# A change to a kernel

A Trainium2 kernel in raw Bass. Each change is traced through the code before it is run; then its result is given, and at the end why.

## The inputs

The reference program's inputs, by name, type and shape:

~~~text
x: float32 [4, 32, 128]
ctx_1024: float32 [4, 512, 128]
L0_xattn_Wq_c: float32 [128, 128]
L0_xattn_bq_c: float32 [128]
L0_xattn_Wk_s: float32 [128, 128]
L0_xattn_bk_s: float32 [128]
L0_xattn_Wv_s: float32 [128, 128]
L0_xattn_bv_s: float32 [128]
L0_xattn_Wq_s: float32 [128, 128]
L0_xattn_bq_s: float32 [128]
L0_xattn_Wk_c: float32 [128, 128]
L0_xattn_bk_c: float32 [128]
L0_xattn_Wv_c: float32 [128, 128]
L0_xattn_bv_c: float32 [128]
L0_xattn_Wg: float32 [128, 256]
L0_xattn_bg: float32 [128]
L0_attn_wq1: float32 [16, 128, 8]
L0_attn_wk1: float32 [16, 128, 8]
L0_attn_wq2: float32 [16, 128, 8]
L0_attn_wk2: float32 [16, 128, 8]
L0_attn_wv: float32 [16, 128, 8]
L0_attn_ln_gamma: float32 [128]
L0_attn_ln_beta: float32 [128]
L0_attn_lamb: float32 []
L0_ffn_ln_w: float32 [128]
L0_ffn_Wg: float32 [128, 8]
L0_ffn_bg: float32 [8]
L0_ffn_W1a: float32 [8, 128, 512]
L0_ffn_b1a: float32 [8, 512]
L0_ffn_W1b: float32 [8, 128, 512]
L0_ffn_b1b: float32 [8, 512]
L0_ffn_W2: float32 [8, 512, 128]
L0_ffn_b2: float32 [8, 128]
L1_xattn_Wq: float32 [128, 128]
L1_xattn_bq: float32 [128]
L1_xattn_Wk: float32 [128, 128]
L1_xattn_bk: float32 [128]
L1_xattn_Wv: float32 [128, 128]
L1_xattn_bv: float32 [128]
L1_xattn_Wo: float32 [128, 128]
L1_xattn_bo: float32 [128]
L1_attn_W_query: float32 [128, 128]
L1_attn_W_key: float32 [128, 128]
L1_attn_W_value: float32 [128, 128]
L1_attn_W_proj: float32 [128, 128]
L1_attn_b_proj: float32 [128]
L1_ffn_up: float32 [8, 256, 128]
L1_ffn_gate: float32 [8, 256, 128]
L1_ffn_down: float32 [8, 128, 256]
L1_ffn_router: float32 [8, 128]
L1_ffn_w_up_s: float32 [256, 128]
L1_ffn_w_gate_s: float32 [256, 128]
L1_ffn_w_down_s: float32 [128, 256]
~~~

## The kernel

This version passes the check below. Parts that the changes do not touch are left out, as marked.

~~~python
from contextlib import ExitStack
import numpy as np
import concourse.bass as bass
from concourse import mybir
F32 = mybir.dt.float32
U32 = mybir.dt.uint32
ALU = mybir.AluOpType
ACT = mybir.ActivationFunctionType
AX = mybir.AxisListType.X
P = 128
B, L, D = 4, 32, 128
NCTX = 512
KC = NCTX // P
H, DH = 16, 8
NJ, HL = 4, 4
QW = D // NJ
E0N, F0 = 8, 512
FC0 = F0 // P
E1N, F1 = 8, 256
FC1 = F1 // P
R = NCTX // L
LO = R // 2 - 1
EPS = 1e-5
RMS_EPS = float(np.finfo(np.float32).eps)
SC0 = float(D) ** -0.5
SCH = float(DH) ** -0.5
(C_BQC, C_BKS, C_BVS, C_BQS, C_BKC, C_BVC, C_BG, C_LNW, C_BQ1, C_BK1, C_BV1) = range(11)
C_B1A = 11
C_B1B = C_B1A + E0N * FC0
N_COLS = C_B1B + E0N * FC0
R_GAMMA, R_BETA, R_BO, R_BPROJ, R_BG, R_LAMB = 0, D, 2 * D, 3 * D, 4 * D, 4 * D + E0N
N_ROWS = R_LAMB + 1
K_ID = 0
K_MF = K_ID + P
K_MQ = K_MF + HL
K_SEL = K_MQ + NJ
K_IOTA = K_SEL + L
K_ALIBI = K_IOTA + E0N
K_MH = K_ALIBI + NJ * L
N_CONST = K_MH + H
MASKED = -1e30
N = dict(start=9, y1=1, qc=2, qp=2, b_s2=2, s2=0, b_p0=1, p0=2, b_pc=0, pc=2, b_s2c=0, b_c2s=0, c2s=1, b_g=5, g=1, b_o0=4, o0=3, y2=1, b_v1=0, v1=0, b_s1=2, s1=0, b_e1=0, e1=2, a1=10, y3=1, b_x=10, b_y4=3, ux=1, ax=0, un=2, ox=5, y5=1, v3=1, s3=3, a3=1, o3=8, y6=1)
def shape_constants():
    k = np.zeros((P, N_CONST), np.float32)
    p = np.arange(P)
    k[:, K_ID:K_ID + P] = np.eye(P)
    k[:, K_MF:K_MF + HL] = (p[:, None] // DH) % HL == np.arange(HL)
    k[:, K_MQ:K_MQ + NJ] = p[:, None] // QW == np.arange(NJ)
    k[:, K_SEL:K_SEL + L] = p[:, None] % L == np.arange(L)
    k[:, K_IOTA:K_IOTA + E0N] = np.arange(E0N)
    k[:, K_MH:K_MH + H] = (p[:, None] // DH == np.arange(H)) * np.float32(SCH)
    slopes = np.float32(2.0) ** (np.float32(-8.0) * np.arange(1, H + 1, dtype=np.float32) / np.float32(H))
    for j in range(NJ):
        for hl in range(HL):
            t = np.arange(L, dtype=np.float32)
            bias = slopes[j * HL + hl] * (t[None, :] - t[:, None])
            bias[t[None, :] > t[:, None]] = MASKED
            k[hl * L:(hl + 1) * L, K_ALIBI + j * L:K_ALIBI + (j + 1) * L] = bias
    return k
def build(nc, A, out):
    with ExitStack() as ctx:
        def sb(name, shape, dt=F32):
            return ctx.enter_context(nc.sbuf_tensor(name, shape, dt))
        class Sems(dict):
            def __missing__(self, name):
                self[name] = ctx.enter_context(nc.semaphore(name))
                return self[name]
        s = Sems()
        x0 = sb("x0", [P, D])
        con = sb("con", [P, N_CONST])
        col = sb("col", [P, N_COLS])
        row = sb("row", [P, N_ROWS])
        w0 = sb("w0", [P, 8, D])
        w1 = sb("w1", [P, 5, D])
        w2 = sb("w2", [P, 8, D])
        wr = sb("wr", [P, 2, E0N])
        b2 = sb("b2", [E0N, D])
        ctxT = sb("ctxT", [P, B * NCTX])
        ctxN = sb("ctxN", [P, B * KC, D])
        wab = sb("wab", [P, E0N, 2, F0])
        wdn = sb("wdn", [P, E0N, FC0, D])
        wgu = sb("wgu", [P, E1N + 1, 2, F1])
        wdo = sb("wdo", [P, E1N + 1, FC1, D])
        ident = con[:, K_ID:K_ID + P]
        mask_f = con[:, K_MF:K_MF + HL]
        mask_q = con[:, K_MQ:K_MQ + NJ]
        sel = con[:, K_SEL:K_SEL + L]
        iota = con[:, K_IOTA:K_IOTA + E0N]
        alibi = con[:, K_ALIBI:K_ALIBI + NJ * L]
        mask_h = con[:, K_MH:K_MH + H]
        def cv(i):
            return col[:, i:i + 1]
        xeT = [t[:, k * NCTX:(k + 1) * NCTX] for t in (ctxN[:].rearrange("p c k -> p (c k)"), ctxT[:]) for k in range(NJ)]
        qbx = [wab[:, b // 2, b % 2].rearrange("p (h t) -> p h t", t=L) for b in range(B)]
        half = sb("half", [P, 1])
        blank = sb("blank", [P, P])
        warm = sb("warm", [P, 1])
        st6 = sb("st6", [P, 6, 6])
        mv = sb("mv", [P, 6, 2])
        ve = sb("ve", [P, 8])
# ... lines 101 to 104 left out
        qcT = sb("qcT", [P, P])
        kcT = sb("kcT", [P, P])
        vc = sb("vc", [P, D])
        qpT = sb("qpT", [P, P])
        qbk = sb("qbk", [P, 1])
        qsT = sb("qsT", [P, 2, P])
        m0 = sb("m0", [P, 4])
        e0 = sb("e0", [P, NCTX])
        p0T = sb("p0T", [P, KC, P])
        pcN = sb("pcN", [P, P])
        pcT = sb("pcT", [P, P])
        c2sT = sb("c2sT", [P, P])
        s2 = sb("s2", [P, 2, L])
        e2 = sb("e2", [P, 2, L])
        p2 = sb("p2", [P, 2, L])
# ... lines 120 to 136 left out
        rc = sb("rc", [P, 2, B * NJ])
        sm3 = sb("sm3", [P, B * NJ])
        mask2 = sb("mask2", [P, HL])
        rm = sb("rm", [P, 2, B, NJ, HL])
        um = sb("um", [P, 2, B, D])
        gl = sb("gl", [P, D])
        xb = sb("xb", [P, D])
        oml = sb("oml", [P, 1])
        tz = sb("tz", [P, D])
        qb3, kb3, ex3, eT3, rm3, um3 = qb[:, 0], kb[:, 0], ex[:, 0], eT[:, 0], rm[:, 0], um[:, 0]
        mx3, rc3 = mx[:, 0], rc[:, 0]
        aT3 = sb("aT3", [P, P])
        kx = sb("kx", [P, B, NCTX])
        vx = sb("vx", [P, B, KC, D])
        qxT = sb("qxT", [P, P])
        nmx = sb("nmx", [P, B * NJ])
        xe = sb("xe", [P, 3, NCTX])
        smx = sb("smx", [P, B * NJ])
        rx = sb("rx", [P, B, NJ])
        uxT = sb("uxT", [P, 2, P])
        rmx = sb("rmx", [P, B, NJ, HL])
        umx = sb("umx", [P, B, D])
        aTx = sb("aTx", [P, P])
        lg = sb("lg", [P, 2, E0N])
        top = sb("top", [P, 2, 8])
        idx = sb("idx", [P, 2, 8], U32)
        idf = sb("idf", [P, 2, 8])
        tw = sb("tw", [P, 6])
        oh = sb("oh", [P, 4, E0N])
        weT = sb("weT", [E0N, P])
        sa = sb("sa", [P, 4, P])
        hT = sb("hT", [P, 2, FC0, P])
        acc = sb("acc", [P, 2, D])
        sa1 = sb("sa1", [P, 3, FC1, P])
        hT1 = sb("hT1", [P, 3, FC1, P])
        acc1 = sb("acc1", [P, 2, D])
        PS = ctx.enter_context(nc.psum_tensor("PS", [P, 8, 512], F32))
        def bs(h):
            return slice(2 * h, 2 * h + 2)
        def gs(h):
            return slice(2 * h * NJ, (2 * h + 2) * NJ)
        T_BANK = (4, 5, 6, 4)
        U_BANK = (0, 1, 5, 7)
        def ab_banks(e, f):
            return (e % 2, 2 + e % 2) if e < E0N - 1 or f < FC0 // 2 else (6, 7)
        def ab_ready(e, f):
            return e + 1 if e < E0N - 1 or f < FC0 // 2 else e + 2
        def bg_bank(u):
            return 2 + u % 2 if u < B else u - B
        block = ctx.enter_context(nc.Block())
        @block.sync
        def _(sp):
            sp.dma_start(x0[:], A["x"]).then_inc(s["x_in"], 16)
            sp.dma_start(con[:], A["con"]).then_inc(s["con_in"], 16)
            sp.dma_start(w0[:, 0:2], A["w0"][:, 0:2]).then_inc(s["w0_in"], 16)
            sp.dma_start(col[:], A["col"]).then_inc(s["col_in"], 16)
            sp.dma_start(ctxT[:], A["ctxT"]).then_inc(s["ctxT_in"], 16)
            sp.dma_start(w0[:, 2:8], A["w0"][:, 2:8]).then_inc(s["w0_rest_in"], 16)
            sp.dma_start(w2[:], A["w2"]).then_inc(s["w2_in"], 16)
            sp.dma_start(ctxN[:], A["ctxN"]).then_inc(s["ctxN_in"], 16)
            sp.dma_start(w1[:], A["w1"]).then_inc(s["w1_in"], 16)
            sp.dma_start(row[:], A["row"].partition_broadcast(P)).then_inc(s["row_in"], 16)
            sp.dma_start(wr[:], A["wr"]).then_inc(s["wr_in"], 16)
            sp.dma_start(b2[:], A["b2"]).then_inc(s["b2_in"], 16)
            for e in range(0, E0N, 2):
                sp.dma_start(wab[:, e:e + 2], A["wab"][:, e:e + 2]).then_inc(s[f"wab{e}_in"], 16)
                sp.dma_start(wdn[:, e:e + 2], A["wdn"][:, e:e + 2]).then_inc(s[f"wdn{e}_in"], 16)
            sp.dma_start(wgu[:], A["wgu"]).then_inc(s["wgu_in"], 16)
            sp.dma_start(wdo[:], A["wdo"]).then_inc(s["wdo_in"], 16)
            sp.wait_ge(s["x"], 5)
            sp.dma_start(out, xs[6][:]).then_inc(s["out_done"], 16)
            sp.wait_ge(s["out_done"], 16)
        @block.gpsimd
        def _(g):
            g.memset(blank[:], 0.0).then_inc(s["blank"], 1)
            g.memset(half[:], -0.5).then_inc(s["half"], 1)
            for tile in (kb, vb):
                last = g.memset(tile[:], 0.0)
            last.then_inc(s["zeros"], 1)
            g.wait_ge(s["half"], 1)
            def rsqrt(k):
                g.wait_ge(s["var"], k + 1)
                g.tensor_tensor(rs[:, k:k + 1], ve[:, k:k + 1], half[:], ALU.pow).then_inc(s["rstd"], 1)
            rsqrt(0)
            rsqrt(1)
            rsqrt(2)
            rsqrt(3)
            rsqrt(4)
            g.wait_ge(s["qxT"], 1)
            for b in range(1, B):
                g.tensor_tensor(qbx[b], qxT[:, b * L:(b + 1) * L].unsqueeze(1).broadcast_to([P, H, L]),
                                mask_h.unsqueeze(2).broadcast_to([P, H, L]), ALU.mult).then_inc(s["qbx"], 1)
            rsqrt(5)
            rsqrt(6)
        @block.vector
        def _(v):
            steps = [0]
            def step():
                steps[0] += 1
                return steps[0]
            def layernorm(k, n):
                src = xs[n]
                v.bn_stats(st6[:, n, :], src[:]).then_inc(s["v_step"], 1)
                v.wait_ge(s["v_step"], step())
                v.bn_aggr(mv[:, n, :], st6[:, n, :]).then_inc(s["v_step"], 1)
                v.wait_ge(s["v_step"], step())
                v.tensor_scalar(ve[:, k:k + 1], mv[:, n, 1:2], EPS, None, ALU.add).then_inc(s["var"], 1)
                v.wait_ge(s["rstd"], k + 1)
                if n:
                    v.wait_ge(s["yN_turned"], n)
                v.tensor_scalar(yN[:], src[:], mv[:, n, 0:1], rs[:, k:k + 1], ALU.subtract, ALU.mult).then_inc(s["yN"], 1)
            v.wait_ge(s["x_in"], 16)
            layernorm(0, 0)
            v.wait_ge(s["yN_turned"], 1)
            v.tensor_copy(yT[:], PS[:, 7, 0:P]).then_inc(s["yT"], 1)
            v.wait_ge(s["col_in"], 16)
            v.wait_ge(s["qc_mm"], 1)
            v.tensor_scalar(qcT[:], PS[:, 7, 0:P], cv(C_BQC), SC0, ALU.add, ALU.mult).then_inc(s["qcT"], 1)
            v.wait_ge(s["qp_mm"], 1)
            v.tensor_copy(qpT[:], PS[:, 7, 0:P]).then_inc(s["qpT"], 1)
            v.tensor_copy(qbk[:], PS[:, 7, P:P + 1]).then_inc(s["qbk"], 1)
            v.tensor_scalar(hbg[:], cv(C_BG), 0.5, None, ALU.mult).then_inc(s["hbg"], 1)
            v.wait_ge(s["zeros"], 1)
            v.tensor_copy(vb[:, :, D:D + NJ], mask_q.unsqueeze(1).broadcast_to([P, B, NJ])).then_inc(s["vb_ones"], 1)
            v.wait_ge(s["s0_mm"], 1)
            v.tensor_reduce(m0[:, 0:1], PS[:, 0, :], AX, ALU.max, negate=True).then_inc(s["v_step"], 1)
            v.wait_ge(s["v_step"], step())
            v.wait_ge(s["qbk"], 1)
            v.scalar_tensor_tensor(m0[:, 1:2], m0[:, 0:1], qbk[:, 0:1], qbk[:], ALU.subtract, ALU.add).then_inc(s["m0b"], 1)
            v.wait_ge(s["s2_mm"], 1)
            sc2 = PS[:, 5, 256:256 + 2 * L].rearrange("p (r s) -> p r s", r=2)
            v.tensor_reduce(m2[:, 0:2], sc2, AX, ALU.max).then_inc(s["v_step"], 1)
            v.wait_ge(s["v_step"], step())
            v.tensor_tensor(s2[:], sc2, m2[:, 0:2].unsqueeze(2).broadcast_to([P, 2, L]), ALU.subtract).then_inc(s["s2"], 1)
            v.wait_ge(s["e0"], 1)
            v.reciprocal(m0[:, 3:4], m0[:, 2:3]).then_inc(s["r0"], 1)
            v.wait_ge(s["e2"], 1)
            v.tensor_reduce(m2[:, 2:4], e2[:], AX, ALU.add).then_inc(s["v_step"], 1)
            v.wait_ge(s["v_step"], step())
            v.reciprocal(m2[:, 4:6], m2[:, 2:4]).then_inc(s["v_step"], 1)
            v.wait_ge(s["v_step"], step())
            v.tensor_tensor(p2[:], e2[:], m2[:, 4:6].unsqueeze(2).broadcast_to([P, 2, L]), ALU.mult).then_inc(s["p2"], 1)
            v.wait_ge(s["p0_turned"], 1)
            v.tensor_copy(p0T[:, 0:2, :], PS[:, 4, 0:2 * P].rearrange("p (c k) -> p c k", c=2)).then_inc(s["p0T_a"], 1)
            v.wait_ge(s["p2"], 1)
            v.tensor_tensor(pa[:], p2[:, 0, :], p2[:, 1, :], ALU.add).then_inc(s["v_step"], 1)
            v.wait_ge(s["v_step"], step())
            v.transpose(paT[:], pa[:]).then_inc(s["v_step"], 1)
            v.wait_ge(s["v_step"], step())
            v.tensor_tensor(paBD[:].rearrange("p (b i) -> p b i", b=B), paT[:].unsqueeze(1).broadcast_to([P, B, L]),
                            mask_q.unsqueeze(2).broadcast_to([P, B, L]), ALU.mult).then_inc(s["paBD"], 1)
            v.wait_ge(s["pc_mm"], 1)
            v.wait_ge(s["r0"], 1)
            v.tensor_scalar(pcN[:], PS[:, 0, 0:P], m0[:, 3:4], None, ALU.mult).then_inc(s["pcN"], 1)
            v.wait_ge(s["pc_turned"], 1)
            v.tensor_copy(pcT[:], PS[:, 1, 0:P]).then_inc(s["pcT"], 1)
            v.wait_ge(s["s2c_mm"], 1)
            v.tensor_scalar(s2cT[:], PS[:, 5, 384:384 + P], 0.5, cv(C_BVC), ALU.mult, ALU.add).then_inc(s["s2cT"], 1)
            v.wait_ge(s["c2s_mm"], 1)
            v.tensor_scalar(c2sT[:], PS[:, 7, 0:P], cv(C_BVS), None, ALU.add).then_inc(s["c2sT"], 1)
            v.wait_ge(s["c2sT"], 1)
            v.wait_ge(s["s2cT"], 1)
            v.tensor_tensor(dif[:], c2sT[:], s2cT[:], ALU.subtract).then_inc(s["v_step"], 1)
            v.wait_ge(s["v_step"], step())
            v.scalar_tensor_tensor(base[:], dif[:], 0.5, s2cT[:], ALU.mult, ALU.add).then_inc(s["base"], 1)
            v.wait_ge(s["th"], 1)
            v.scalar_tensor_tensor(td[:], dif[:], 0.5, th[:], ALU.mult, ALU.mult).then_inc(s["v_step"], 1)
            v.wait_ge(s["v_step"], step())
            v.wait_ge(s["base"], 1)
            v.tensor_tensor(oT0[:], td[:], base[:], ALU.add).then_inc(s["oT0"], 1)
            v.wait_ge(s["o0_turned"], 1)
            v.tensor_tensor(xs[1][:], PS[:, 4, 0:P], x0[:], ALU.add).then_inc(s["x"], 1)
            v.wait_ge(s["x"], 1)
            layernorm(1, 1)
            v.wait_ge(s["yN_turned"], 2)
            v.tensor_copy(yT[:], PS[:, 7, 0:P]).then_inc(s["yT"], 1)
            def spread(dst, src):
                return v.tensor_tensor(dst, src.rearrange("p (b t) -> p b t", b=B).unsqueeze(2).broadcast_to([P, B, HL, L]),
                                       mask_f.unsqueeze(1).unsqueeze(3).broadcast_to([P, B, HL, L]), ALU.mult)
            def softmax_in(dst, peak, src):
                sc = src.rearrange("p (g s) -> p g s", s=L)
                v.tensor_reduce(peak, sc, AX, ALU.max).then_inc(s["v_step"], 1)
                v.wait_ge(s["v_step"], step())
                return v.tensor_tensor(dst.rearrange("p b (j s) -> p (b j) s", s=L), sc,
                                       peak.unsqueeze(2).broadcast_to([P, peak.shape[1], L]), ALU.subtract)
            def products(bank):
                return PS[:, bank, 0:2 * (D + NJ)].rearrange("p (b w) -> p b w", b=2)
            def normaliser(norm, inv, sums, mask):
                v.reciprocal(inv.rearrange("p (b j) -> p b j", b=2), sums).then_inc(s["v_step"], 1)
                v.wait_ge(s["v_step"], step())
                v.tensor_tensor(norm.rearrange("p b j h -> p (b j) h"), mask.unsqueeze(1).broadcast_to([P, 2 * NJ, HL]),
                                inv.unsqueeze(2).broadcast_to([P, 2 * NJ, HL]), ALU.mult).then_inc(s["v_step"], 1)
                return step()
            def blocks(dst, u, norm):
                return v.tensor_tensor(dst.rearrange("p b (g d) -> p b g d", d=DH), u[:, :, 0:D].rearrange("p b (g d) -> p b g d", d=DH),
                                       norm.rearrange("p b j h -> p b (j h)").unsqueeze(3).broadcast_to([P, 2, H, DH]),
                                       ALU.mult)
            v.wait_ge(s["q12_mm"], 1)
            spread(qb[:, 0], PS[:, 6, 0:P]).then_inc(s["qb"], 1)
            v.wait_ge(s["q12_mm"], 2)
            spread(qb[:, 1], PS[:, 7, 0:P]).then_inc(s["qb"], 1)
            v.wait_ge(s["row_in"], 16)
# ... lines 339 to 356 left out
            v.wait_ge(s["a1_mm"], 1)
            a1 = PS[:, 2, 0:D]
            v.bn_stats(st6[:, 5, :], a1).then_inc(s["v_step"], 1)
            v.wait_ge(s["v_step"], step())
            v.bn_aggr(mv[:, 5, :], st6[:, 5, :]).then_inc(s["v_step"], 1)
            v.wait_ge(s["v_step"], step())
            v.tensor_scalar(ve[:, 2:3], mv[:, 5, 1:2], EPS, None, ALU.add).then_inc(s["var"], 1)
            v.wait_ge(s["gl"], 1)
            v.scalar_tensor_tensor(tz[:], a1, mv[:, 5, 0:1], gl[:], ALU.subtract, ALU.mult).then_inc(s["v_step"], 1)
            v.wait_ge(s["v_step"], step())
            v.wait_ge(s["xb"], 1)
# ... lines 368 to 378 left out
            v.wait_ge(s["yN_turned"], 3)
            v.tensor_scalar(yT[:], PS[:, 7, 0:P], cv(C_LNW), None, ALU.mult).then_inc(s["yT"], 1)
            def route(n, bias):
                v.wait_ge(s["lg_mm"], n + 1)
                lgp = PS[:, 6, 0:E0N]
                if bias is None:
                    v.tensor_copy(lg[:, n], lgp).then_inc(s["lg"], 1)
                else:
                    v.tensor_tensor(lg[:, n], lgp, bias, ALU.add).then_inc(s["lg"], 1)
                v.wait_ge(s["lg"], n + 1)
                v.max(top[:, n], lg[:, n]).then_inc(s["v_step"], 1)
# ... lines 390 to 407 left out
            def gate0(e, f):
                n = e * FC0 + f
                v.wait_ge(s["ab_mm"], ab_ready(e, f))
                v.wait_ge(s["sa"], n + 1)
                if e >= 2 and f == 0:
                    v.wait_ge(s["y_mm"], e - 1)
                v.scalar_tensor_tensor(hT[:, e % 2, f], PS[:, ab_banks(e, f)[1], f * P:(f + 1) * P],
                                       cv(C_B1B + n), sa[:, n % 4], ALU.add, ALU.mult).then_inc(s["hT"], 1)
            def add0(e):
                v.wait_ge(s["y_mm"], e + 1)
                v.wait_ge(s["acc"], e + 1)
                v.scalar_tensor_tensor(acc[:, (e + 1) % 2] if e < E0N - 1 else xs[3][:],
                                       PS[:, 4 + e % 2, 0:D], oh[:, 2, e:e + 1], acc[:, e % 2],
                                       ALU.mult, ALU.add).then_inc(s["acc"], 1)
# ... lines 422 to 437 left out
            v.wait_ge(s["qx_mm"], 1)
            v.scalar_tensor_tensor(qbx[0], PS[:, 7, 0:L].unsqueeze(1).broadcast_to([P, H, L]), cv(C_BQ1),
                                   mask_h.unsqueeze(2).broadcast_to([P, H, L]), ALU.add, ALU.mult).then_inc(s["qbx0"], 1)
            v.tensor_scalar(qxT[:], PS[:, 7, 0:P], cv(C_BQ1), None, ALU.add).then_inc(s["qxT"], 1)
            def peak(n):
                v.wait_ge(s["sx_mm"], n + 1)
                v.tensor_reduce(nmx[:, n:n + 1], PS[:, n % NJ, :], AX, ALU.max, negate=True).then_inc(s["nmx"], 1)
            def turned(n):
                v.wait_ge(s["xe_turned"], n + 1)
                if n >= 2 * NJ:
                    v.wait_ge(s["ux_mm"], n // NJ - 1)
                w = slice(0, NCTX if n < B * NJ - 1 else NCTX // 2)
                v.tensor_copy(xeT[n % (2 * NJ)][:, w], PS[:, 5, w]).then_inc(s["xeT_odd"], 1)
            def own_a(b):
                v.wait_ge(s["ux_mm"], b + 1)
                v.tensor_copy(uxT[:, b % 2], PS[:, 6 + b % 2, 0:P]).then_inc(s["uxT"], 1)
                v.reciprocal(rx[:, b], smx[:, b * NJ:(b + 1) * NJ]).then_inc(s["v_step"], 1)
                v.wait_ge(s["v_step"], step())
                v.tensor_tensor(rmx[:, b], rx[:, b].unsqueeze(2).broadcast_to([P, NJ, HL]),
                                mask_q.unsqueeze(1).broadcast_to([P, NJ, HL]), ALU.mult).then_inc(s["rmx"], 1)
            def own_b(b):
                v.wait_ge(s["rmx"], b + 1)
                v.wait_ge(s["ux_turned"], b + 1)
                v.tensor_tensor(umx[:, b].rearrange("p (g d) -> p g d", d=DH),
                                PS[:, 6 + b % 2, P:2 * P].rearrange("p (g d) -> p g d", d=DH),
                                rmx[:, b].rearrange("p j h -> p (j h)").unsqueeze(2).broadcast_to([P, H, DH]),
                                ALU.mult).then_inc(s["umx"], 1)
            def own_c(b):
                v.wait_ge(s["ax_mm"], b + 1)
                v.tensor_scalar(aTx[:, b * L:(b + 1) * L], PS[:, 6 + b % 2, 2 * P:2 * P + L], cv(C_BV1), None, ALU.add).then_inc(s["aTx"], 1)
            v.tensor_tensor(tz[:], xs[3][:], row[:, R_BO:R_BO + D], ALU.add).then_inc(s["x3b"], 1)
            for n in range(B * NJ + 1):
# ... lines 470 to 500 left out
                v.wait_ge(s["v_step"], step())
                ready[h] = normaliser(rm3[:, bs(h)], rc3[:, gs(h)], sm3[:, gs(h)].rearrange("p (b j) -> p b j", b=2), mask_q)
            for h in range(2):
                v.wait_ge(s["u3_mm"], h + 1)
                v.wait_ge(s["v_step"], ready[h])
                blocks(um3[:, bs(h)], products(5 + h), rm3[:, bs(h)]).then_inc(s["um3"], 1)
            v.wait_ge(s["a3_mm"], 1)
            v.tensor_copy(aT3[:], PS[:, 4, 0:P]).then_inc(s["aT3"], 1)
            v.tensor_tensor(tz[:], xs[4][:], row[:, R_BPROJ:R_BPROJ + D], ALU.add).then_inc(s["v_step"], 1)
            v.wait_ge(s["v_step"], step())
            v.wait_ge(s["o3_mm"], 1)
            v.tensor_tensor(xs[5][:], PS[:, 7, 0:P], tz[:], ALU.add).then_inc(s["x"], 1)
            v.wait_ge(s["x"], 4)
            layernorm(6, 5)
            v.wait_ge(s["yN_turned"], 6)
            v.tensor_copy(yT[:], PS[:, 7, 0:P]).then_inc(s["yT"], 1)
            route(1, None)
            v.wait_ge(s["idf"], 2)
            v.tensor_scalar(oh[:, 3], iota, idf[:, 1, 0:1], None, ALU.is_equal).then_inc(s["oh3"], 1)
            for n in range(E1N + 2):
                if n <= E1N:
                    v.wait_ge(s["sa1"], n + 1)
                    if n >= 3:
                        v.wait_ge(s["y1_mm"], n - 2)
                    v.tensor_tensor(hT1[:, n % 3], PS[:, n % 4, 256:512].rearrange("p (f t) -> p f t", f=FC1),
                                    sa1[:, n % 3], ALU.mult).then_inc(s["hT1"], 1)
                if n >= 1:
                    k = n - 1
                    v.wait_ge(s["y1_mm"], k + 1)
                    src = PS[:, 4 + k % 2, 0:D]
                    if k == 0:
                        v.tensor_tensor(acc1[:, 0], src, xs[5][:], ALU.add).then_inc(s["acc1"], 1)
                    else:
                        v.wait_ge(s["acc1"], k)
                        v.wait_ge(s["oh3"], 1)
                        last = v.scalar_tensor_tensor(acc1[:, k % 2] if k < E1N else xs[6][:], src, oh[:, 3, k - 1:k],
                                                      acc1[:, (k - 1) % 2], ALU.mult, ALU.add)
                        last.then_inc(s["acc1"] if k < E1N else s["x"], 1)
        @block.scalar
        def _(a):
            def bg_out(u):
                a.wait_ge(s["bg_mm"], u + 1)
                src = PS[:, bg_bank(u), :]
                if u < B:
                    a.activation(kx[:, u], src, ACT.Identity, bias=cv(C_BK1)).then_inc(s["bg_out"], 1)
                else:
                    a.activation(vx[:, u - B].rearrange("p c k -> p (c k)"), src, ACT.Copy).then_inc(s["bg_out"], 1)
            values = vb[:, :, 0:D].rearrange("p b (j w) -> p b j w", j=NJ)
            def diagonal(dst, src):
                for q in range(NJ):
                    r = slice(q * QW, (q + 1) * QW)
                    last = a.activation(dst[r, :, q], src[r], ACT.Copy)
                return last
            a.wait_ge(s["half"], 1)
            a.activation(warm[:], half[:], ACT.Exp)
            a.wait_ge(s["col_in"], 16)
            a.wait_ge(s["kc_mm"], 1)
            a.activation(kcT[:], PS[:, 6, 0:P], ACT.Identity, bias=cv(C_BKC)).then_inc(s["kcT"], 1)
            a.wait_ge(s["qs_mm"], 1)
            a.activation(qsT[:].rearrange("p r t -> p (r t)"), PS[:, 4, 0:2 * P], ACT.Identity, bias=cv(C_BQS)).then_inc(s["qsT"], 1)
            a.wait_ge(s["m0b"], 1)
            a.activation(e0[:], PS[:, 0, :], ACT.Exp, bias=m0[:, 1:2], accum_out=m0[:, 2:3]).then_inc(s["e0"], 1)
            a.wait_ge(s["vc_mm"], 1)
            a.activation(vc[:], PS[:, 7, 0:P], ACT.Copy).then_inc(s["vc"], 1)
            a.wait_ge(s["s2"], 1)
            a.activation(e2[:], s2[:], ACT.Exp, scale=SC0).then_inc(s["e2"], 1)
            a.wait_ge(s["p0_turned"], 1)
            a.activation(p0T[:, 2:4, :], PS[:, 6, 0:2 * P].rearrange("p (c k) -> p c k", c=2), ACT.Copy).then_inc(s["p0T_b"], 1)
            a.wait_ge(s["g_mm"], 1)
            a.wait_ge(s["hbg"], 1)
            a.activation(th[:], PS[:, 6, 0:P], ACT.Tanh, bias=hbg[:, 0:1], scale=0.5).then_inc(s["th"], 1)
            for u in range(3):
                bg_out(u)
            a.wait_ge(s["zeros"], 1)
            for n in range(2):
                a.wait_ge(s["k12_mm"], n + 1)
                diagonal(kb[:, n], PS[:, 5 - n, 0:P].rearrange("p (b s) -> p b s", b=B)).then_inc(s["kb"], 1)
            a.wait_ge(s["v1_mm"], 1)
            diagonal(values, PS[:, 0, 0:P].rearrange("p (b w) -> p b w", b=B)).then_inc(s["vb"], 1)
            def exp1(k):
                n, h = divmod(k, 2)
                part = ex[:, n, bs(h)].rearrange("p b k -> p (b k)")
                a.wait_ge(s["ex1_sub"], k + 1)
                a.activation(part, part, ACT.Exp, scale=SCH).then_inc(s["ex1"], 1)
            def turned1(k):
                n, h = divmod(k, 2)
                a.wait_ge(s["e1_turned"], k + 1)
                a.activation(eT[:, n, bs(h)].rearrange("p b k -> p (b k)"), PS[:, T_BANK[k], 0:2 * P], ACT.Copy).then_inc(s["eT"], 1)
            exp1(0)
            for k in range(3):
                exp1(k + 1)
                turned1(k)
            turned1(3)
            bg_out(3)
            a.wait_ge(s["tw_d"], 1)
            a.activation(tw[:, 1:2], tw[:, 0:1], ACT.Exp).then_inc(s["tw_e"], 1)
            for e in range(E0N):
                for f in range(FC0):
                    n = e * FC0 + f
                    a.wait_ge(s["ab_mm"], ab_ready(e, f))
                    if n >= 4:
                        a.wait_ge(s["hT"], n - 3)
                    a.activation(sa[:, n % 4], PS[:, ab_banks(e, f)[0], f * P:(f + 1) * P], ACT.Silu, bias=cv(C_B1A + n)).then_inc(s["sa"], 1)
            def ex_tile(n):
                a.wait_ge(s["nmx"], n + 1)
                if n >= 3:
                    a.wait_ge(s["xe_turned"], n - 2)
                a.activation(xe[:, n % 3], PS[:, n % NJ, :], ACT.Exp, bias=nmx[:, n:n + 1],
                             accum_out=smx[:, n:n + 1]).then_inc(s["xe"], 1)
            def turned(n):
                a.wait_ge(s["xe_turned"], n + 1)
                if n >= 2 * NJ:
                    a.wait_ge(s["ux_mm"], n // NJ - 1)
                a.activation(xeT[n % (2 * NJ)], PS[:, 4, :], ACT.Copy).then_inc(s["xeT_even"], 1)
            for u in range(B, 2 * B):
                bg_out(u)
            for n in range(B * NJ + 1):
                if n < B * NJ:
                    ex_tile(n)
                if n % 2:
                    turned(n - 1)
            a.wait_ge(s["xe_turned"], B * NJ)
            half_tile = slice(NCTX // 2, NCTX)
            a.activation(xeT[2 * NJ - 1][:, half_tile], PS[:, 0, half_tile], ACT.Copy).then_inc(s["xeT_last"], 1)
            a.wait_ge(s["k3_mm"], 1)
            diagonal(kb3, PS[:, 5, 0:P].rearrange("p (b s) -> p b s", b=B)).then_inc(s["kb"], 1)
            a.wait_ge(s["v3_mm"], 1)
            diagonal(values, PS[:, 4, 0:P].rearrange("p (b w) -> p b w", b=B)).then_inc(s["vb3"], 1)
            for h in range(2):
                part = ex3[:, 2 * h:2 * h + 2].rearrange("p b k -> p (b k)")
                a.wait_ge(s["ex3_sub"], h + 1)
                a.activation(part, part, ACT.Exp, scale=SCH).then_inc(s["ex3"], 1)
            for h in range(2):
                a.wait_ge(s["e3_turned"], h + 1)
                a.activation(eT3[:, 2 * h:2 * h + 2].rearrange("p b k -> p (b k)"), PS[:, 2 + h, 0:2 * P], ACT.Copy).then_inc(s["eT3"], 1)
            for n in range(E1N + 1):
                a.wait_ge(s["gu_mm"], n + 1)
                if n >= 3:
                    a.wait_ge(s["hT1"], n - 2)
                a.activation(sa1[:, n % 3], PS[:, n % 4, 0:256].rearrange("p (f t) -> p f t", f=FC1), ACT.Silu).then_inc(s["sa1"], 1)
        @block.tensor
        def _(t):
            def mm(o, lhsT, rhs, start=True, stop=True):
                return t.matmul(o, lhsT, rhs, start=start, stop=stop, skip_group_check=True)
            def turn_y(n):
                t.wait_ge(s["yN"], n)
                t.transpose(PS[:, 7, 0:P], yN[:], ident).then_inc(s["yN_turned"], 1)
            def fill(bank, n):
                for _ in range(n):
                    mm(PS[:, bank, 0:P], blank[:], blank[:])
            piece = [0]
            def bg(n):
                for k in range(piece[0], piece[0] + n):
                    u, c = divmod(k, KC)
                    if k == 0:
                        t.wait_ge(s["w2_in"], 16)
                    if 2 <= u < B and c == 0:
                        t.wait_ge(s["bg_out"], u - 1)
                    part = ctxT[:, (u % B) * NCTX + c * P:(u % B) * NCTX + (c + 1) * P]
                    o = PS[:, bg_bank(u), c * P:(c + 1) * P]
                    last = mm(o, w2[:, 1], part) if u < B else mm(o, part, w2[:, 2])
                    if c == KC - 1:
                        last.then_inc(s["bg_mm"], 1)
                piece[0] += n
            t.wait_ge(s["blank"], 1)
            fill(1, N["start"])
            t.wait_ge(s["con_in"], 16)
            turn_y(1)
            fill(1, N["y1"])
            t.wait_ge(s["w0_in"], 16)
            t.wait_ge(s["yT"], 1)
            mm(PS[:, 7, 0:P], w0[:, 0], yT[:]).then_inc(s["qc_mm"], 1)
            fill(1, N["qc"])
            t.wait_ge(s["qcT"], 1)
            mm(PS[:, 7, 0:P], w0[:, 1], qcT[:])
            mm(PS[:, 7, P:P + 1], qcT[:], cv(C_BKS)).then_inc(s["qp_mm"], 1)
            fill(1, N["qp"])
            t.wait_ge(s["ctxT_in"], 16)
            t.wait_ge(s["qpT"], 1)
            for b in range(B):
                last = mm(PS[b * L:(b + 1) * L, 0, :], qpT[:, b * L:(b + 1) * L], ctxT[:, b * NCTX:(b + 1) * NCTX])
            last.then_inc(s["s0_mm"], 1)
            t.wait_ge(s["w0_rest_in"], 16)
            mm(PS[:, 6, 0:P], w0[:, 4], yT[:]).then_inc(s["kc_mm"], 1)
            near = ctxT[:].rearrange("c (b i r) -> c r b i", b=B, r=R)
            for r in range(2):
                last = mm(PS[:, 4, r * P:(r + 1) * P], w0[:, 3], near[:, LO + r])
            last.then_inc(s["qs_mm"], 1)
            t.wait_ge(s["qsT"], 1)
            t.wait_ge(s["kcT"], 1)
            for r in range(2):
                for b in range(B):
                    last = mm(PS[b * L:(b + 1) * L, 5, 256 + r * L:256 + (r + 1) * L],
                              qsT[:, r, b * L:(b + 1) * L], kcT[:, b * L:(b + 1) * L])
            last.then_inc(s["s2_mm"], 1)
            t.wait_ge(s["qbk"], 1)
            mm(PS[:, 7, 0:P], yT[:], w0[:, 5]).then_inc(s["vc_mm"], 1)
            bg(N["b_s2"])
            fill(1, N["s2"])
            t.wait_ge(s["e0"], 1)
            for c in range(KC):
                last = t.transpose(PS[:, 4 + 2 * (c // 2), (c % 2) * P:(c % 2 + 1) * P], e0[:, c * P:(c + 1) * P], ident)
            last.then_inc(s["p0_turned"], 1)
            bg(N["b_p0"])
            fill(1, N["p0"])
            t.wait_ge(s["p0T_a"], 1)
            t.wait_ge(s["p0T_b"], 1)
            t.wait_ge(s["ctxN_in"], 16)
            for c in range(KC):
                for b in range(B):
                    last = mm(PS[b * L:(b + 1) * L, 0, 0:D], p0T[:, c, b * L:(b + 1) * L], ctxN[:, b * KC + c],
                              start=(c == 0), stop=(c == KC - 1))
            last.then_inc(s["pc_mm"], 1)
            bg(N["b_pc"])
            fill(1, N["pc"])
            t.wait_ge(s["pcN"], 1)
            t.transpose(PS[:, 1, 0:P], pcN[:], ident).then_inc(s["pc_turned"], 1)
            t.wait_ge(s["paBD"], 1)
            t.wait_ge(s["vc"], 1)
            mm(PS[:, 5, 384:384 + P], vc[:], paBD[:]).then_inc(s["s2c_mm"], 1)
            bg(N["b_s2c"])
            t.wait_ge(s["pcT"], 1)
            mm(PS[:, 7, 0:P], w0[:, 2], pcT[:]).then_inc(s["c2s_mm"], 1)
            bg(N["b_c2s"])
            fill(1, N["c2s"])
            t.wait_ge(s["s2cT"], 1)
            t.wait_ge(s["c2sT"], 1)
            mm(PS[:, 6, 0:P], w0[:, 7], s2cT[:], stop=False)
            mm(PS[:, 6, 0:P], w0[:, 6], c2sT[:], start=False).then_inc(s["g_mm"], 1)
            bg(N["b_g"])
            fill(1, N["g"])
            t.wait_ge(s["oT0"], 1)
            t.transpose(PS[:, 4, 0:P], oT0[:], ident).then_inc(s["o0_turned"], 1)
            bg(N["b_o0"])
            fill(1, N["o0"])
            turn_y(2)
            fill(1, N["y2"])
            t.wait_ge(s["yT"], 2)
            t.wait_ge(s["w1_in"], 16)
            mm(PS[:, 6, 0:P], w1[:, 0], yT[:]).then_inc(s["q12_mm"], 1)
            mm(PS[:, 5, 0:P], w1[:, 1], yT[:]).then_inc(s["k12_mm"], 1)
            mm(PS[:, 7, 0:P], w1[:, 2], yT[:]).then_inc(s["q12_mm"], 1)
            mm(PS[:, 4, 0:P], w1[:, 3], yT[:]).then_inc(s["k12_mm"], 1)
            def values_mm(bank, w):
                for b in range(B):
                    for q in range(NJ):
                        last = mm(PS[q * L:(q + 1) * L, bank, b * QW:(b + 1) * QW], yT[:, b * L:(b + 1) * L], w[:, q * QW:(q + 1) * QW])
                return last
            values_mm(0, w1[:, 4]).then_inc(s["v1_mm"], 1)
            bg(N["b_v1"])
            fill(1, N["v1"])
            for n in range(2):
                t.wait_ge(s["qb"], n + 1)
                t.wait_ge(s["kb"], n + 1)
                for b in range(B):
                    last = mm(PS[:, 6 + n, b * P:(b + 1) * P], qb[:, n, b].rearrange("p h t -> p (h t)"),
                              kb[:, n, b].rearrange("p j s -> p (j s)"))
                last.then_inc(s["s1_mm"], 1)
            bg(N["b_s1"])
            fill(1, N["s1"])
            def turn1(k):
                n, h = divmod(k, 2)
                t.wait_ge(s["ex1"], k + 1)
                if k == 3:
                    t.wait_ge(s["eT"], 1)
                for b in range(2):
                    last = t.transpose(PS[:, T_BANK[k], b * P:(b + 1) * P], ex[:, n, 2 * h + b], ident)
                last.then_inc(s["e1_turned"], 1)
            def products(bank, eT_of, h):
                for b in range(2):
                    last = mm(PS[:, bank, b * (D + NJ):(b + 1) * (D + NJ)], eT_of[:, 2 * h + b], vb[:, 2 * h + b])
                return last
            def value1(k):
                t.wait_ge(s["eT"], k + 1)
                products(U_BANK[k], eT[:, k // 2], k % 2).then_inc(s["u1_mm"], 1)
            turn1(0)
            turn1(1)
            bg(N["b_e1"])
            fill(1, N["e1"])
            t.wait_ge(s["vb"], 1)
            t.wait_ge(s["vb_ones"], 1)
# ... lines 782 to 794 left out
            bg(B * KC - piece[0])
            fill(1, N["a1"])
            turn_y(3)
            fill(1, N["y3"])
            t.wait_ge(s["yT"], 3)
            t.wait_ge(s["wr_in"], 16)
# ... lines 801 to 814 left out
            def down0(e):
                if e % 2 == 0:
                    t.wait_ge(s[f"wdn{e}_in"], 16)
                if e >= 2:
                    t.wait_ge(s["acc"], e)
                for f in range(FC0):
                    t.wait_ge(s["hT"], FC0 * e + f + 1)
                    last = mm(PS[:, 4 + e % 2, 0:D], hT[:, e % 2, f], wdn[:, e, f], start=(f == 0), stop=(f == FC0 - 1))
                last.then_inc(s["y_mm"], 1)
            up0(0)
            for e in range(E0N):
# ... lines 826 to 831 left out
                if e == 0:
                    t.wait_ge(s["weT"], 1)
                    t.wait_ge(s["b2_in"], 16)
                    mm(PS[:, 6, 0:P], weT[:], b2[:]).then_inc(s["b2_mm"], 1)
            bg(N["b_x"])
            turn_y(4)
            bg(N["b_y4"])
            t.wait_ge(s["yT"], 4)
            mm(PS[:, 7, 0:P], w2[:, 0], yT[:]).then_inc(s["qx_mm"], 1)
# ... lines 841 to 843 left out
            def score(n):
                b, j = divmod(n, NJ)
                if b and j == 0:
                    t.wait_ge(s["qbx"], b)
                if n < NJ:
                    t.wait_ge(s["bg_out"], B + n + 1)
                else:
                    t.wait_ge(s["xe"], n - NJ + 1)
                mm(PS[:, j, :], qbx[b][:, j * HL:(j + 1) * HL].rearrange("p h t -> p (h t)"), kx[:, b]).then_inc(s["sx_mm"], 1)
            def copied(n):
                if n == B * NJ - 1:
                    t.wait_ge(s["xeT_last"], 1)
                t.wait_ge(s["xeT_odd"] if n % 2 else s["xeT_even"], n // 2 + 1)
            def turn(n):
                t.wait_ge(s["xe"], n + 1)
                if n >= 2:
                    copied(n - 2)
                for c in range(KC):
                    bank = 0 if n == B * NJ - 1 and c >= KC // 2 else 4 + n % 2
                    last = t.transpose(PS[:, bank, c * P:(c + 1) * P], xe[:, n % 3, c * P:(c + 1) * P], ident)
                last.then_inc(s["xe_turned"], 1)
            def values(b):
                if b >= 2:
                    t.wait_ge(s["aTx"], b - 1)
                for n in range(NJ * b, NJ * (b + 1)):
                    copied(n)
                for c in range(KC):
                    for j in range(NJ):
                        q = slice(j * QW, (j + 1) * QW)
                        last = mm(PS[q, 6 + b % 2, 0:P], vx[:, b, c, q], xeT[(NJ * b + j) % (2 * NJ)][:, c * P:(c + 1) * P],
                                  start=(c == 0), stop=(c == KC - 1))
                last.then_inc(s["ux_mm"], 1)
            def unturn(b):
                t.wait_ge(s["uxT"], b + 1)
                t.transpose(PS[:, 6 + b % 2, P:2 * P], uxT[:, b % 2], ident).then_inc(s["ux_turned"], 1)
            def fold(b):
                t.wait_ge(s["umx"], b + 1)
                mm(PS[:, 6 + b % 2, 2 * P:2 * P + L], umx[:, b], sel).then_inc(s["ax_mm"], 1)
# ... lines 882 to 895 left out
            unturn(B - 2)
            fill(3, N["ux"])
            fold(B - 2)
            values(B - 1)
            unturn(B - 1)
            fill(3, N["un"])
            fold(B - 1)
            fill(3, N["ax"])
            t.wait_ge(s["aTx"], B)
            mm(PS[:, 5, 0:P], aTx[:], w2[:, 3]).then_inc(s["ox_mm"], 1)
            for h in range(2):
                mm(PS[:, h, 0:2 * P].rearrange("p (b k) -> p b k", b=2), ident, alibi.unsqueeze(1).broadcast_to([P, 2, NJ * L]),
                   stop=False)
            fill(3, N["ox"])
            turn_y(5)
            fill(3, N["y5"])
            t.wait_ge(s["yT"], 5)
            mm(PS[:, 6, 0:P], w2[:, 4], yT[:]).then_inc(s["q3_mm"], 1)
            mm(PS[:, 5, 0:P], w2[:, 5], yT[:]).then_inc(s["k3_mm"], 1)
            values_mm(4, w2[:, 6]).then_inc(s["v3_mm"], 1)
            fill(3, N["v3"])
            t.wait_ge(s["qb3"], 1)
            t.wait_ge(s["kb"], 3)
            for b in range(B):
                last = mm(PS[:, b // 2, b % 2 * P:(b % 2 + 1) * P], qb3[:, b].rearrange("p h t -> p (h t)"),
                          kb3[:, b].rearrange("p j s -> p (j s)"), start=False)
                if b % 2:
                    last.then_inc(s["s3_mm"], 1)
            fill(3, N["s3"])
            for b in range(B):
                if b % 2 == 0:
# ... lines 927 to 938 left out
            last.then_inc(s["a3_mm"], 1)
            fill(3, N["a3"])
            t.wait_ge(s["aT3"], 1)
            mm(PS[:, 7, 0:P], aT3[:], w2[:, 7]).then_inc(s["o3_mm"], 1)
            fill(3, N["o3"])
            turn_y(6)
            fill(3, N["y6"])
            t.wait_ge(s["yT"], 6)
            mm(PS[:, 6, 0:E0N], yT[:], wr[:, 1]).then_inc(s["lg_mm"], 1)
            t.wait_ge(s["wgu_in"], 16)
            t.wait_ge(s["wdo_in"], 16)
            def up1(n):
                if n >= 4:
                    t.wait_ge(s["hT1"], n - 3)
                for k in range(2):
                    for f in range(FC1):
                        last = mm(PS[:, n % 4, (k * FC1 + f) * P:(k * FC1 + f + 1) * P], wgu[:, n, k, f * P:(f + 1) * P], yT[:])
                last.then_inc(s["gu_mm"], 1)
            def down1(n):
                if n >= 2:
                    t.wait_ge(s["acc1"], n - 1)
                t.wait_ge(s["hT1"], n + 1)
                for f in range(FC1):
                    last = mm(PS[:, 4 + n % 2, 0:D], hT1[:, n % 3, f], wdo[:, n, f], start=(f == 0), stop=(f == FC1 - 1))
                last.then_inc(s["y1_mm"], 1)
# ... lines 964 to 969 left out
def kernel(**inputs):
    import concourse.bacc as bacc
    from concourse.bass_utils import run_bass_kernel_spmd
    I = {k: np.asarray(a) for k, a in inputs.items()}
    ctx = I["ctx_1024"].reshape(B * NCTX, D)
    def stack(*ws):
        return np.stack(ws, 1)
    def heads(w):
        return w.transpose(1, 0, 2).reshape(D, D)
    def chunks(w):
        return w.reshape(w.shape[0], -1, P, w.shape[2]).transpose(2, 0, 1, 3)
# ... lines 981 to 987 left out
    arrays = {
# ... lines 989 to 991 left out
        "row": np.concatenate([I["L0_attn_ln_gamma"], I["L0_attn_ln_beta"], I[x1 + "bo"], I["L1_attn_b_proj"],
                               I["L0_ffn_bg"], I["L0_attn_lamb"].reshape(1)]),
        "w0": stack(I[x0 + "Wq_c"].T, I[x0 + "Wk_s"], I[x0 + "Wv_s"].T, I[x0 + "Wq_s"].T, I[x0 + "Wk_c"].T,
                    I[x0 + "Wv_c"].T, I[x0 + "Wg"][:, :D].T, I[x0 + "Wg"][:, D:].T),
        "w1": stack(*[heads(I["L0_attn_" + n]) for n in ("wq1", "wk1", "wq2", "wk2", "wv")]),
# ... lines 997 to 1000 left out
        "ctxT": ctx.T,
        "ctxN": ctx.reshape(B * KC, P, D).transpose(1, 0, 2),
        "wab": np.stack([I["L0_ffn_W1a"], I["L0_ffn_W1b"]]).transpose(2, 1, 0, 3),
        "wdn": chunks(I["L0_ffn_W2"]),
# ... lines 1005 to 1008 left out
    A = {}
    for name, a in arrays.items():
        arrays[name] = a = np.ascontiguousarray(a)
        A[name] = nc.dram_tensor(f"in_{name}", a.shape, mybir.dt.from_np(a.dtype), kind="ExternalInput").ap()
    out = nc.dram_tensor("out_x", (P, D), F32, kind="ExternalOutput").ap()
# ... lines 1014 to 1017 left out
~~~

## The check

Each version is built for the chip and then run in the instruction-level simulator with its race detector on. The run must end, and the outputs must be finite and agree with the reference within bounds. A version can fail by a data race, a semaphore race, a deadlock, NaN or inf, wrong values, a read of memory that it has not written, or a refusal by the build. The simulator fills memory that was never written with NaN and refuses most reads of bytes that still belong to an earlier tile.

## Change 1, to the kernel above

~~~diff
--- before.py
+++ after.py
@@ -39,7 +39,7 @@
 K_MH = K_ALIBI + NJ * L
 N_CONST = K_MH + H
 MASKED = -1e30
-N = dict(start=9, y1=1, qc=2, qp=2, b_s2=2, s2=0, b_p0=1, p0=2, b_pc=0, pc=2, b_s2c=0, b_c2s=0, c2s=1, b_g=5, g=1, b_o0=4, o0=3, y2=1, b_v1=0, v1=0, b_s1=2, s1=0, b_e1=0, e1=2, a1=10, y3=1, b_x=10, b_y4=3, ux=1, ax=0, un=2, ox=5, y5=1, v3=1, s3=3, a3=1, o3=8, y6=1)
+N = dict(start=9, y1=1, qc=2, qp=2, b_s2=0, s2=4, b_p0=0, p0=1, b_pc=0, pc=2, b_s2c=0, b_c2s=0, c2s=1, b_g=5, g=1, b_o0=4, o0=3, y2=1, b_v1=0, v1=0, b_s1=2, s1=0, b_e1=0, e1=2, a1=10, y3=1, b_x=10, b_y4=3, ux=1, ax=0, un=2, ox=5, y5=1, v3=1, s3=3, a3=1, o3=8, y6=1)
 def shape_constants():
     k = np.zeros((P, N_CONST), np.float32)
     p = np.arange(P)
@@ -192,8 +192,8 @@
             sp.dma_start(col[:], A["col"]).then_inc(s["col_in"], 16)
             sp.dma_start(ctxT[:], A["ctxT"]).then_inc(s["ctxT_in"], 16)
             sp.dma_start(w0[:, 2:8], A["w0"][:, 2:8]).then_inc(s["w0_rest_in"], 16)
+            sp.dma_start(ctxN[:], A["ctxN"]).then_inc(s["ctxN_in"], 16)
             sp.dma_start(w2[:], A["w2"]).then_inc(s["w2_in"], 16)
-            sp.dma_start(ctxN[:], A["ctxN"]).then_inc(s["ctxN_in"], 16)
             sp.dma_start(w1[:], A["w1"]).then_inc(s["w1_in"], 16)
             sp.dma_start(row[:], A["row"].partition_broadcast(P)).then_inc(s["row_in"], 16)
             sp.dma_start(wr[:], A["wr"]).then_inc(s["wr_in"], 16)
@@ -263,6 +263,8 @@
             v.wait_ge(s["v_step"], step())
             v.wait_ge(s["qbk"], 1)
             v.scalar_tensor_tensor(m0[:, 1:2], m0[:, 0:1], qbk[:, 0:1], qbk[:], ALU.subtract, ALU.add).then_inc(s["m0b"], 1)
+            v.wait_ge(s["p0_turned"], 1)
+            v.tensor_copy(p0T[:, 0:2, :], PS[:, 4, 0:2 * P].rearrange("p (c k) -> p c k", c=2)).then_inc(s["p0T_a"], 1)
             v.wait_ge(s["s2_mm"], 1)
             sc2 = PS[:, 5, 256:256 + 2 * L].rearrange("p (r s) -> p r s", r=2)
             v.tensor_reduce(m2[:, 0:2], sc2, AX, ALU.max).then_inc(s["v_step"], 1)
@@ -276,8 +278,6 @@
             v.reciprocal(m2[:, 4:6], m2[:, 2:4]).then_inc(s["v_step"], 1)
             v.wait_ge(s["v_step"], step())
             v.tensor_tensor(p2[:], e2[:], m2[:, 4:6].unsqueeze(2).broadcast_to([P, 2, L]), ALU.mult).then_inc(s["p2"], 1)
-            v.wait_ge(s["p0_turned"], 1)
-            v.tensor_copy(p0T[:, 0:2, :], PS[:, 4, 0:2 * P].rearrange("p (c k) -> p c k", c=2)).then_inc(s["p0T_a"], 1)
             v.wait_ge(s["p2"], 1)
             v.tensor_tensor(pa[:], p2[:, 0, :], p2[:, 1, :], ALU.add).then_inc(s["v_step"], 1)
             v.wait_ge(s["v_step"], step())
@@ -556,16 +556,16 @@
             a.wait_ge(s["col_in"], 16)
             a.wait_ge(s["kc_mm"], 1)
             a.activation(kcT[:], PS[:, 6, 0:P], ACT.Identity, bias=cv(C_BKC)).then_inc(s["kcT"], 1)
+            a.wait_ge(s["m0b"], 1)
+            a.activation(e0[:], PS[:, 0, :], ACT.Exp, bias=m0[:, 1:2], accum_out=m0[:, 2:3]).then_inc(s["e0"], 1)
             a.wait_ge(s["qs_mm"], 1)
             a.activation(qsT[:].rearrange("p r t -> p (r t)"), PS[:, 4, 0:2 * P], ACT.Identity, bias=cv(C_BQS)).then_inc(s["qsT"], 1)
-            a.wait_ge(s["m0b"], 1)
-            a.activation(e0[:], PS[:, 0, :], ACT.Exp, bias=m0[:, 1:2], accum_out=m0[:, 2:3]).then_inc(s["e0"], 1)
+            a.wait_ge(s["p0_turned"], 1)
+            a.activation(p0T[:, 2:4, :], PS[:, 6, 0:2 * P].rearrange("p (c k) -> p c k", c=2), ACT.Copy).then_inc(s["p0T_b"], 1)
             a.wait_ge(s["vc_mm"], 1)
             a.activation(vc[:], PS[:, 7, 0:P], ACT.Copy).then_inc(s["vc"], 1)
             a.wait_ge(s["s2"], 1)
             a.activation(e2[:], s2[:], ACT.Exp, scale=SC0).then_inc(s["e2"], 1)
-            a.wait_ge(s["p0_turned"], 1)
-            a.activation(p0T[:, 2:4, :], PS[:, 6, 0:2 * P].rearrange("p (c k) -> p c k", c=2), ACT.Copy).then_inc(s["p0T_b"], 1)
             a.wait_ge(s["g_mm"], 1)
             a.wait_ge(s["hbg"], 1)
             a.activation(th[:], PS[:, 6, 0:P], ACT.Tanh, bias=hbg[:, 0:1], scale=0.5).then_inc(s["th"], 1)
@@ -686,13 +686,6 @@
             for r in range(2):
                 last = mm(PS[:, 4, r * P:(r + 1) * P], w0[:, 3], near[:, LO + r])
             last.then_inc(s["qs_mm"], 1)
-            t.wait_ge(s["qsT"], 1)
-            t.wait_ge(s["kcT"], 1)
-            for r in range(2):
-                for b in range(B):
-                    last = mm(PS[b * L:(b + 1) * L, 5, 256 + r * L:256 + (r + 1) * L],
-                              qsT[:, r, b * L:(b + 1) * L], kcT[:, b * L:(b + 1) * L])
-            last.then_inc(s["s2_mm"], 1)
             t.wait_ge(s["qbk"], 1)
             mm(PS[:, 7, 0:P], yT[:], w0[:, 5]).then_inc(s["vc_mm"], 1)
             bg(N["b_s2"])
@@ -701,6 +694,13 @@
             for c in range(KC):
                 last = t.transpose(PS[:, 4 + 2 * (c // 2), (c % 2) * P:(c % 2 + 1) * P], e0[:, c * P:(c + 1) * P], ident)
             last.then_inc(s["p0_turned"], 1)
+            t.wait_ge(s["qsT"], 1)
+            t.wait_ge(s["kcT"], 1)
+            for r in range(2):
+                for b in range(B):
+                    last = mm(PS[b * L:(b + 1) * L, 5, 256 + r * L:256 + (r + 1) * L],
+                              qsT[:, r, b * L:(b + 1) * L], kcT[:, b * L:(b + 1) * L])
+            last.then_inc(s["s2_mm"], 1)
             bg(N["b_p0"])
             fill(1, N["p0"])
             t.wait_ge(s["p0T_a"], 1)
~~~

### Trace

1. The hunks in order.
   - `N`: `b_s2` 2→0, `s2` 0→4, `b_p0` 1→0, `p0` 2→1. This alters `bg` piece counts (banks 2, 3) and fills (bank 1).
   - Sync: the `ctxN` load moves ahead of `w2`; each keeps its own semaphore.
   - Vector: the `p0T[:, 0:2]` copy from bank 4, with its `p0_turned` wait, moves from after `p2` to after `m0b`.
   - Scalar: `e0` (bank 0) moves before `qsT` (bank 4). The `p0T[:, 2:4]` copy (bank 6) moves before `vc` (bank 7).
   - Tensor: the `s2_mm` block (bank 5, columns 256 to 319) moves, with its waits on `qsT` and `kcT`, from before `vc_mm` to after the `p0_turned` transposes.

2. Sync. `ctxN_in` and `w2_in` each count one DMA of 16. Consumers wait on those names: `t.wait_ge(s["ctxN_in"], 16)` before the `pc` matmuls and `w2_in` at `k == 0` in `bg`. The swap closes there.

3. Does the early vector wait make a cycle? Vector issues `m0b`, then waits `p0_turned`. Scalar's `e0` needs only `m0b` and earlier work; tensor's transposes need `e0`, after `vc_mm`, which needs `qbk`. Vector has already issued `qbk`. Then `s2_mm` needs `qsT` and `kcT`, both free of `s2`. No cycle here.

4. The removed waits. Before, tensor passed `t.wait_ge(s["qsT"], 1)` and `t.wait_ge(s["kcT"], 1)` before the transposes into banks 4 and 6. Now between `qs_mm` and those transposes stand only the waits on `qbk` and `e0`. Do `e0` and `qbk` still cover the old readers of the banks?
   - Bank 6: scalar reads `PS[:, 6, 0:P]` for `kcT` before it runs `e0`. The ScalarE queue is strict FIFO, and `e0` is signalled after the earlier activation in that queue.
   - Bank 4: `qs_mm` writes `PS[:, 4, 0:2 * P]`, and scalar reads that range for `qsT`, now after `e0`.
   - Transposes c=0 and c=1 go to bank 4 + 2*(c // 2) = 4, columns 0..127 and 128..255, exactly the range that `qsT` reads.

   With `e0` at 1 tensor may write bank 4 while scalar is only starting the `qsT` activation. The `e0` increment says nothing about an instruction issued after it. `p0_turned` is waited on by scalar only after `qsT`, so it does not order the two the other way either. The Trainium skill's PSUM page says a TensorE write and a ScalarE access to one bank and quadrant at once raise a collision. This is an unordered write against a read of the same bytes.

5. Bank 4 further: vector's `p0T_a` copy waits `p0_turned`, but that does not order it after `qsT` either. It adds read-with-read bank contact, another symptom of the same missing order. Scalar's copy from bank 6 waits `p0_turned`; `g_mm` later rewrites bank 6 only after tensor waited on `p0T_b`, which closes that. `vc` reads bank 7 later; `c2s_mm` writes bank 7 after `t.wait_ge(s["vc"], 1)`, which closes that.

6. Do the lower `bg` counts still meet every wait? Old sum through `b_o0`: 2+0+1+0+0+0+5+4 = 12 pieces including `b_pc`, `b_s2c`, `b_c2s` at 0, so units 0, 1, 2 finished and `bg_mm` reached 3. New sum: 5+4 = 9, so k runs 0 to 8.
   - `bg_mm` increments at k=3 and k=7, giving 2.
   - Piece k=8 is unit 2, c=0, and waits `bg_out` 1, which scalar supplies after `th`.
   - Scalar then runs `for u in range(3): bg_out(u)`; u=2 waits `bg_mm` 3 and stops there.
   - Tensor goes on through `v1_mm`, `bg(N["b_v1"])` with 0 pieces, then waits `kb` 1 at n=0.
   - `kb` is incremented by `diagonal(kb[:, n], ...)`, after scalar's loop over `bg_out`.

   Tensor's next `bg(N["b_s1"])` comes after that wait, and even its 2 pieces reach only k=10. Scalar and tensor therefore wait on each other for ever.

7. Two faults stand: the bank 4 race between the p0 transposes and the `qsT` read, and the later hang at `bg_mm` 3 against `kb` 1. Both hold on every schedule: nothing orders the race, and the counts fix the hang. The race lies in the first attention scores; the hang comes only after the first layer's second normalisation. With the race detector on, the race is met first, so a data race is forecast, with deadlock the alternative should races be reported only at the end of a run.

Verdict before the run: it fails with a data race (chance of passing: 2 in 100).

### Result

The version failed with a data race.

~~~text
PsumBankConflict: PSUM bank conflict (core 0): PE WRITE(PS) and the earlier Activation READ(PS) both use PSUM bank 4, partitions 0-31, and nothing orders them: the earlier instruction is Activation instruction #4 and engine PE is only synchronized with Activation instructions through #3.
Prior Instruction I-650 : ACT Activation wait:S[qs_mm]>=1 out=[dt.float32@qsT_set:[[256, 128], [1, 256]]] in=[dt.float32@PS_set+2048:[[4096, 128], [1, 256]], dt.float32@col_set+3:[[75, 128], [1, 1]], 1, 0] func=ActivationFunctionType.Identity  update:S[qsT]++1
Current Instruction I-954 :  PE Matmult wait:S[e0]>=1 out=[dt.float32@PS_set+2048:[[4096, 128], [1, 128]]] in=[dt.float32@con_set:[[320, 128], [1, 128]], dt.float32@e0_set:[[512, 128], [1, 128]]] start_tensor_calc=True stop_tensor_calc=True is_transpose=True tile_size=(128, 128) tile_position=(0, 0) 
~~~

## Trying a fix

Step 4 found it: I-954, the bank 4 transpose behind `e0`, is ordered only through Activation instruction #3, while I-650, the `qsT` read, is #4. The transposes must wait on `qsT`. Step 6's hang also needs three `bg` pieces restored; raising `b_g` keeps them late.

~~~diff
--- before.py
+++ after.py
@@ -40,5 +40,5 @@
 N_CONST = K_MH + H
 MASKED = -1e30
-N = dict(start=9, y1=1, qc=2, qp=2, b_s2=0, s2=4, b_p0=0, p0=1, b_pc=0, pc=2, b_s2c=0, b_c2s=0, c2s=1, b_g=5, g=1, b_o0=4, o0=3, y2=1, b_v1=0, v1=0, b_s1=2, s1=0, b_e1=0, e1=2, a1=10, y3=1, b_x=10, b_y4=3, ux=1, ax=0, un=2, ox=5, y5=1, v3=1, s3=3, a3=1, o3=8, y6=1)
+N = dict(start=9, y1=1, qc=2, qp=2, b_s2=0, s2=4, b_p0=0, p0=1, b_pc=0, pc=2, b_s2c=0, b_c2s=0, c2s=1, b_g=8, g=1, b_o0=4, o0=3, y2=1, b_v1=0, v1=0, b_s1=2, s1=0, b_e1=0, e1=2, a1=10, y3=1, b_x=10, b_y4=3, ux=1, ax=0, un=2, ox=5, y5=1, v3=1, s3=3, a3=1, o3=8, y6=1)
 def shape_constants():
     k = np.zeros((P, N_CONST), np.float32)
@@ -692,8 +692,8 @@
             fill(1, N["s2"])
             t.wait_ge(s["e0"], 1)
+            t.wait_ge(s["qsT"], 1)
             for c in range(KC):
                 last = t.transpose(PS[:, 4 + 2 * (c // 2), (c % 2) * P:(c % 2 + 1) * P], e0[:, c * P:(c + 1) * P], ident)
             last.then_inc(s["p0_turned"], 1)
-            t.wait_ge(s["qsT"], 1)
             t.wait_ge(s["kcT"], 1)
             for r in range(2):
~~~

`qsT` needs only `qs_mm`, already issued, so the new wait closes no cycle and also orders the later vector read of bank 4. With `b_g=8` and `b_o0=4`, pieces 0 to 11 finish three units, so `bg_mm` reaches 3 before tensor waits on `kb`. Piece 8 waits on `bg_out` 1, which follows `th` and the issued `g_mm`. The remaining risk lies in the left-out lines, and it is small. Chance of passing: 93 in 100.

The patched version passed the check.

The run confirms that the two edits together pass; neither was tried alone, and the patched version was not run on a chip. The wait on `qsT` cures the race, and the three added pieces remove the counted hang. Given up is the overlap of the `qsT` activation with the transposes into banks 4 and 6; for bank 4 that overlap was the race itself. Issuing `qsT` before `e0` again would also order bank 4, but takes back one move of the change.

## Why change 1 failed

The deciding rule, from the message, is that two engines on one PSUM bank and quadrant need an order, and a wait by itself covers nothing that the other queue issues after the instruction that carries the increment. The Trainium skill's PSUM page says the chip does not arbitrate. In the first kernel two things ordered the `qsT` read before the transposes: the wait on `qsT` stood before them, and scalar issued `qsT` before `e0`. The change removed both. A chip run could be harmed, both by a collision and by `qsT` reading transposed `e0` values.

The second fault, by count and not run alone, has its own rule: pieces issued before a wait must complete every unit that the awaited queue needs first.

The trace in hindsight. Step 4 decided the race: "The `e0` increment says nothing about an instruction issued after it." The recount of step 6 holds too. The first result settles step 7's doubt over which fault is reported first; the hang itself was never run. The read-with-read contact of step 5 is gone in the patched version, since `p0_turned` now follows the wait on `qsT`. No deciding step rested on left-out lines.

To carry over. When a block is moved together with its waits, check which reads and writes those waits also ordered before the instructions left behind, and whether a remaining wait still covers them or they are now issued after its increment. When counts of interleaved pieces change, recount the semaphore each consumer needs.
